# A change to a kernel

A Trainium2 kernel in raw Bass. Each change is traced through the code before it is run; then its result is given, and at the end why.

## The inputs

From the reference program:

~~~python
kernel_name = 'mk_metaformer_d1_conv_nhwc256_r4_3808c6'
~~~

The reference program's inputs, by name, type and shape:

~~~text
x: float32 [4, 32, 32, 64]
L0_conv_ln_g: float32 [64]
L0_conv_ln_b: float32 [64]
L0_conv_in_proj_w: float32 [256, 64]
L0_conv_conv_w: float32 [128, 4]
L0_conv_conv_b: float32 [128]
L0_conv_x_proj_w: float32 [36, 128]
L0_conv_dt_proj_w: float32 [128, 4]
L0_conv_dt_proj_b: float32 [128]
L0_conv_A_log: float32 [128, 16]
L0_conv_D: float32 [128]
L0_conv_out_proj_w: float32 [64, 128]
L0_conv_proj_w: float32 [64, 64]
L0_conv_proj_b: float32 [64]
L0_conv_skip_scale: float32 [1]
L0_ffn_gate_w: float32 [64, 8]
L0_ffn_gate_b: float32 [8]
L0_ffn_w1: float32 [8, 64, 256]
L0_ffn_b1: float32 [8, 256]
L0_ffn_w2: float32 [8, 256, 64]
L0_ffn_b2: float32 [8, 64]
~~~

## The kernel

This version passes the check below. Parts that the changes do not touch are left out, as marked.

~~~python
from contextlib import ExitStack
import concourse.bass as bass
from concourse import mybir
ALU = mybir.AluOpType
ACT = mybir.ActivationFunctionType
AX = mybir.AxisListType.X
F32 = mybir.dt.float32
BF16 = mybir.dt.bfloat16
I32 = mybir.dt.int32
P = 128
B, H, W, C = 4, 32, 32, 64
L = H * W
T = L // P
DI = 2 * C
N = 16
R = 4
TAPS = 4
HALF = 512
E, F = 8, 256
CAP = (B * L * 5 // 4 + E - 1) // E
ET = CAP // P
LN_C_EPS, LN_EPS = 1e-6, 1e-5
R_ONE, R_RES, R_PRB, R_ID, ROW = C, C + 1, 2 * C + 1, 2 * C + 2, 2 * C + 3
NOWHERE = 1 << 20
SENT = 16 * (T + 1)
class Chain:
    def __init__(self, eng, sem, turn, steps):
        self.eng, self.sem, self.base, self.steps, self.n = eng, sem, turn * steps, steps, 0
    def __call__(self, ins):
        self.n += 1
        assert self.n <= self.steps
        ins.then_inc(self.sem, 1)
        self.eng.wait_ge(self.sem, self.base + self.n)
    def end(self):
        assert self.n == self.steps, (self.n, self.steps)
def metaformer_layer(nc, x, ln_g, ln_b, in_proj_w, conv_w, conv_b, x_proj_w, dt_proj_w, dt_proj_b, A_log,
# ... lines 37 to 40 left out
    slots_dram = nc.dram_tensor("slots", (E * CAP, ROW), F32, kind="Internal").ap()
    with ExitStack() as ctx:
        def sb(name, shape, dt=F32):
            return ctx.enter_context(nc.sbuf_tensor(name, shape, dt))
        def sem(name):
            return ctx.enter_context(nc.semaphore(name))
        Bp = ctx.enter_context(nc.psum_tensor("Bp", [P, L], F32))
        Cp = ctx.enter_context(nc.psum_tensor("Cp", [P, L], F32))
        Yp = ctx.enter_context(nc.psum_tensor("Yp", [P, L], F32))
        M0 = ctx.enter_context(nc.psum_tensor("M0", [P, HALF], F32))
        M1 = ctx.enter_context(nc.psum_tensor("M1", [P, HALF], F32))
        ident = sb("ident", [P, P])
# ... lines 53 to 66 left out
        gcol = sb("gcol", [C, 1])
        bcol = sb("bcol", [C, 1])
        cw = sb("cw", [P, TAPS])
        cb = sb("cb", [P, 1])
# ... lines 71 to 73 left out
        dtb = sb("dtb", [P, 1])
# ... lines 75 to 79 left out
        pb = sb("pb", [1, C])
        last1 = sb("last1", [1, C + 1])
        gfold = sb("gfold", [C, C + 1])
        skcol = sb("skcol", [C, 1])
        skipI = sb("skipI", [C, C])
        gw = sb("gw", [C + 1, E])
        w1s = sb("w1s", [C, E, F])
        w2s = sb("w2s", [P, E, 2, C])
        b1r = sb("b1r", [2 * E, P])
        b1c = sb("b1c", [P, 2 * E])
# ... lines 90 to 99 left out
        PW = sb("PW", [C + 1, C])
# ... lines 101 to 107 left out
        fz = sb("fz", [P, B, T, C])
        skx = fz
        zt = sb("zt", [P, T, C + 1])
        xnT = sb("xnT", [P, L + 3])
# ... lines 112 to 117 left out
        dA = sb("dA", [P, 3, L])
        bx = sb("bx", [P, 2, L])
        h = sb("h", [P, 3, L])
        prod = sb("prod", [P, 4, L])
# ... lines 122 to 135 left out
        before = sb("before", [P, E, T + 1], BF16)
# ... lines 137 to 139 left out
        def within(buf, start, *dims):
            size = 1
            for d in dims:
                size *= d
            flat = buf[:, :, :].rearrange("p a l -> p (a l)")[:, start:start + size]
            names = "abcd"[:len(dims)]
            if len(dims) == 1:
                return flat
            return flat.rearrange(f"p ({' '.join(names)}) -> p {' '.join(names)}",
                                  **{k: d for k, d in zip(names[1:], dims[1:])})
        wi = within(dA, 0, 2, C)
# ... lines 151 to 153 left out
        rows3 = within(csb, 0, 3, ET, ROW)
        rows1 = within(bx, 0, 1, ET, ROW)
        xe = [rows4[:, i] for i in range(4)] + [rows3[:, i] for i in range(3)] + [rows1[:, 0]]
        xT = within(prod, 0, 2, CAP)[0:C]
        h0 = within(prod, 2 * CAP, 2, CAP)
        h1 = within(prod, 4 * CAP, 2, CAP)
        ye = within(dA, 0, 4, ET, C)
# ... lines 161 to 163 left out
        w_first, w_in, late_in = sem("w_first"), sem("w_in"), sem("late_in")
        pool_const, pool_init = sem("pool_const"), sem("pool_init")
        sel_done, taps_done = sem("sel_done"), sem("taps_done")
        conv_tr, conv_ev, w_fold, w_tr, w_ev, w_mm, w_ready, aneg_done, a_exp = map(
            sem, "conv_tr conv_ev w_fold w_tr w_ev w_mm w_ready aneg_done a_exp".split())
        n_sum, n_mean, n_xm, n_sq, n_var, n_rstd, n_z = map(sem, "n_sum n_mean n_xm n_sq n_var n_rstd n_z".split())
        (f_z, f_tr, f_top, f_bot, f_mx, f_xcr, f_mz, f_zr, f_silu, f_gate, f_sk, f_skx, f_bc, f_hi, f_rest, f_mid, f_lo, f_btr,
         f_parts, f_dt, f_am, f_ln, f_less, f_pick, f_log, f_delta, f_du) = map(sem, (
             "f_z f_tr f_top f_bot f_mx f_xcr f_mz f_zr f_silu f_gate f_sk f_skx f_bc f_hi f_rest f_mid f_lo f_btr "
             "f_parts f_dt f_am f_ln f_less f_pick f_log f_delta f_du").split())
        s_B, s_mul, s_dA, s_scan, s_C, s_ccp, s_pD, s_pP, s_sum = map(sem, (
            "s_B s_mul s_dA s_scan s_C s_ccp s_pD s_pP s_sum").split())
# ... lines 176 to 179 left out
        fill_done = sem("fill_done")
        e_in = [sem(f"e_in{e}") for e in range(E)]
        e_out = [sem(f"e_out{i}") for i in range(2)]
        e_tr, e_xT, e_up, e_h0, e_h1, e_dn, e_y, e_yo, e_dve, e_diff = map(sem, (
            "e_tr e_xT e_up e_h0 e_h1 e_dn e_y e_yo e_dve e_diff").split())
        def at(buf, b):
            return buf[:, bass.ds(b, 1), :].rearrange("p b l -> p (b l)")
        def at_half(buf, b, q):
            return buf[:, bass.ds(b, 1), q * HALF:(q + 1) * HALF].rearrange("p b l -> p (b l)")
        def at_tiles(buf, b):
            return buf[:, bass.ds(b, 1), :, :].rearrange("p b t c -> p (b t) c")
        def over(col, n):
            return col.unsqueeze(2).broadcast_to([P, col.shape[1], n])
        def first(b):
            return isinstance(b, int) and b == 0
        def tiles(psum, n, k=T):
            return psum.rearrange("p (t c) -> p t c", t=k)[:, :, 0:n]
        HB = [slice(0, HALF), slice(HALF, L)]
        def bank(f, stage, q):
            if not first(f):
                return M0[:, :]
            return {"norm": (M0[:, :], M1[:, :]), "conv": (Yp[:, HB[0]], Yp[:, HB[1]]),
                    "gate": (Cp[:, HB[0]], Cp[:, HB[1]]), "skip": (M0[:, :],),
                    "step": (Yp[:, HB[0]], Yp[:, HB[1]]), "rows": (M1[:, :],)}[stage][q]
        def rows_psum(f):
            return bank(f, "rows", 0)[:, 0:T * 2 * N].rearrange("p (t r) -> p t r", t=T)
        block = ctx.enter_context(nc.Block())
        M0b = M0[:, :].bitcast(BF16)
        @block.sync
        def _(sp):
            sp.dma_start(xs_in[:, 0], x_dram[0]).then_inc(x_first, 16)
            for dst, src in ((wi[:, :, :], in_proj_w.rearrange("(h p) c -> p h c", p=P)), (cw[:, :], conv_w)):
                sp.dma_start(dst, src).then_inc(w_first, 16)
            for dst, src in ((gcol[:, :], ln_g.unsqueeze(1)), (bcol[:, :], ln_b.unsqueeze(1)),
                             (cb[:, :], conv_b.unsqueeze(1)), (dtb[:, :], dt_proj_b.unsqueeze(1)),
                             (xbc[:, :], x_proj_w[R:R + 2 * N, :]), (xdt[:, :], x_proj_w[0:R, :]),
                             (dtw[:, :], dt_proj_w), (alog[:, :], A_log), (Dcol[:, :], D.unsqueeze(1)),
                             (wo[:, :], out_proj_w), (pw[:, :], proj_w), (pb[:, :], proj_b.unsqueeze(0)),
                             (skcol[:, :], skip_scale.unsqueeze(0).broadcast_to([C, 1])),
                             (b1r[:, :], b1.rearrange("e (h f) -> (e h) f", h=2))):
                sp.dma_start(dst, src).then_inc(w_in, 16)
            sp.dma_start(xs_in[:, 1:B], x_dram[1:B].rearrange("b p t c -> p b t c")).then_inc(x_rest, 16)
            for dst, src in ((gw[0:C, :], gate_w), (gw[C:C + 1, :], gate_b.unsqueeze(0)),
                             (w1s[:, :, :], w1.rearrange("e c f -> c e f")),
                             (w2s[:, :, :, :], w2.rearrange("e (h f) c -> f e h c", h=2)),
                             (b2s[:, :, :], b2.unsqueeze(0).broadcast_to([P, E, C]))):
                sp.dma_start(dst, src).then_inc(late_in, 16)
            sp.wait_ge(b_sent, 16 + SENT * B)
            for e in range(E):
                sp.dma_start(xe[e], slots_dram[e * CAP:(e + 1) * CAP, :].rearrange("(k p) r -> p k r", p=P)
                             ).then_inc(e_in[e], 16)
        @block.gpsimd
        def _(pool):
# ... lines 233 to 272 left out
            def rstd(link, s, var_sum, o):
                link(po.tensor_tensor(s[:, o, :], s[:, var_sum, :], invC[:, 0:T], ALU.mult))
                link(po.tensor_tensor(s[:, o + 1, :], s[:, o, :], eps5[:, :], ALU.add))
                link(po.tensor_tensor(s[:, o + 2, :], s[:, o + 1, :], mhalf[:, 0:T], ALU.pow))
            def input_norm(k, b0, b1):
                c, m = slice(b0 * T, b1 * T), (b1 - b0) * T
                z, xin = (buf[:, b0:b1].rearrange("p b t c -> p (b t) c") for buf in (fz, xs_in))
                pool.wait_ge(n_sum, k + 1)
                po.tensor_tensor(fs[:, 1, c], fs[:, 0, c], invC[:, 0:m], ALU.mult).then_inc(n_mean, 1)
                pool.wait_ge(n_mean, k + 1)
                po.tensor_tensor(z, xin, over(fs[:, 1, c], C), ALU.subtract).then_inc(n_xm, 1)
                pool.wait_ge(n_var, k + 1)
                link = Chain(pool, n_rstd, k, 3)
                link(po.tensor_tensor(fs[:, 3, c], fs[:, 2, c], in_scale[:, 0:m], ALU.mult))
                link(po.tensor_tensor(fs[:, 4, c], fs[:, 3, c], in_eps[:, 0:m], ALU.add))
                link(po.tensor_tensor(fs[:, 5, c], fs[:, 4, c], mhalf[:, 0:m], ALU.pow))
                link.end()
                po.tensor_tensor(z, z, over(fs[:, 5, c], C), ALU.mult).then_inc(n_z, 1)
            def scan(s, n):
                j = n // 2
                pool.wait_ge(s_ccp, 8 * s + j + 1)
                pool.wait_ge(s_scan, 16 * s + n + 1)
                if not (first(s) and j < 2):
                    pool.wait_ge(s_sum, 16 * s + n - 3)
                po.tensor_tensor(prod[:, 2 + j % 2, :], h[:, 1 + j % 2, :], csb[:, j % 2, :],
                                 ALU.mult).then_inc(s_pP, 1)
            def front(f, n):
                if n == 14:
                    pool.wait_ge(f_ln, f + 1)
                    po.tensor_tensor(tabs[:, :], yt_free[:, :], tabs[:, :], ALU.subtract).then_inc(f_less, 1)
            def back(g, n):
                if n in (3, 8):
                    k = 0 if n == 3 else 1
                    pool.wait_ge((b_sum, b_sum3)[k], g + 1)
                    o = 10 * k
                    link = Chain(pool, b_pool, 2 * g + k, 4)
                    link(po.tensor_tensor(bs[:, o + 1, :], bs[:, o, :], invC[:, 0:T], ALU.mult))
                    src = (y2[:, :, :], rows[:, :, R_RES:R_RES + C])[k]
                    po.tensor_tensor(bxm[:, :, :], src, over(bs[:, o + 1, :], C),
                                     ALU.subtract).then_inc((b_xm, b_xm3)[k], 1)
                    links[k] = link
                if n in (4, 10):
                    k = 0 if n == 4 else 1
                    o = 10 * k
                    pool.wait_ge((b_var, b_var3)[k], g + 1)
                    link = links[k]
                    rstd(link, bs, o + 2, o + 3)
                    link.end()
                    dst = (n2[:, :, 0:C], rows[:, :, 0:C])[k]
                    po.tensor_tensor(dst, bxm[:, :, :], over(bs[:, o + 5, :], C),
                                     ALU.mult).then_inc((b_n2, b_h3)[k], 1)
                if n == 16:
                    pool.wait_ge(b_idx, g + 1)
                    po.tensor_tensor(slot[:, :], chosen[:, :], zero[:, :], ALU.add)
                    pool.drain()
                    po.dma_start(out_dram[bass.ds(g, 1)].rearrange("b p t c -> p (b t) c"),
                                 rows[:, :, R_RES:R_RES + C]).then_inc(b_sent, 16)
                    for t in range(T):
                        po.indirect_dma_start(slots_dram[:, :], bass.IndirectOffsetOnAxis(ap=slot[:, t:t + 1], axis=0),
                                              rows[:, t, :], None, bounds_check=last_slot,
                                              oob_is_err=False).then_inc(b_sent, 16)
            links = [None, None]
            last_slot = po.to_reg(E * CAP - 1)
            input_norm(0, 0, 1)
            input_norm(1, 1, B)
            front(0, 14)
            def step(s, has_front, has_back):
                for n in range(16):
                    if has_back:
                        back(s - 1, n)
                    if has_front:
                        front(s + 1, n)
                    if n % 2:
                        scan(s, n)
                if has_back:
                    back(s - 1, 16)
# ... lines 349 to 364 left out
        def _(act):
            ac = nc.scalar
            def act_set():
                ac.preload_act_table_set("natural_log_exp_and_others")
            def front(f, n):
                if n in (1, 2):
                    q = n - 1
                    if first(f) and q == 0:
                        act.wait_ge(w_in, 16 * 14)
                    act.wait_ge(f_tr, 2 * f + q + 1)
                    ac.activation(xnT[0:C, 3 + q * HALF:3 + (q + 1) * HALF], bank(f, "norm", q)[0:C], ACT.Identity,
                                  bias=bcol[:, :], scale=gcol[:, :]).then_inc(f_top, 1)
                if first(f):
                    if n in (4, 5):
                        q = n - 4
                        act.wait_ge(f_mx, q + 1)
                        ac.activation(u[:, 0, HB[q]], bank(f, "conv", q), ACT.Silu, bias=cb[:, :])
                        ins = ac.activation(yt_free[:, HB[q]], bank(f, "conv", q), ACT.Silu, bias=cb[:, :])
# ... lines 383 to 392 left out
                else:
# ... lines 394 to 397 left out
                    if n in (6, 7):
                        q = n - 6
                        act.wait_ge(f_mz, 2 * f + q + 1)
                        ac.activation(at_half(sz, f, q), M0[:, :], ACT.Copy).then_inc(f_zr, 1)
                    if n == 7:
                        act.drain()
                        ac.activation(yt_free[:, :], at(u, f), ACT.Silu)
                        ac.activation(at(u, f), at(u, f), ACT.Silu).then_inc(f_silu, 1)
                        ac.activation(at(sz, f), at(sz, f), ACT.Silu).then_inc(f_gate, 1)
                        act_set()
                if n == 8:
                    act.wait_ge(f_sk, f + 1)
                    ac.activation(at_tiles(skx, f), tiles(bank(f, "skip", 0), C), ACT.Copy).then_inc(f_skx, 1)
                if n in (10, 11):
                    q = n - 10
                    act.wait_ge(f_dt, 2 * f + q + 1)
                    ac.activation(tabs[:, HB[q]], bank(f, "step", q), ACT.Abs, bias=dtb[:, :])
                    ac.activation(trel[:, HB[q]], bank(f, "step", q), ACT.Relu, bias=dtb[:, :]).then_inc(f_am, 1)
                if n == 11:
                    act.drain()
# ... lines 418 to 420 left out
                if n == 12:
# ... lines 422 to 425 left out
                    ac.activation(tabs[:, :], yt_free[:, :], ACT.Ln)
                    ac.activation(yt_free[:, :], yt_free[:, :], ACT.Copy, bias=-1.0).then_inc(f_ln, 1)
                if n == 14:
                    act.wait_ge(f_btr, f + 1)
                    ac.activation(at(parts, f), M0b[0:96, :], ACT.Copy).then_inc(f_parts, 1)
            def decay(s, n):
                if not (first(s) and n < 3):
                    act.wait_ge(s_scan, 16 * s + n - 2)
                ac.activation(dA[:, n % 3, :], delta[:, :], ACT.Exp, scale=aneg[:, n:n + 1]).then_inc(s_dA, 1)
            def scan(s, n):
                if n + 2 < 16:
                    decay(s, n + 2)
                if n % 2:
                    j = n // 2
                    act.wait_ge(s_C, 16 * s + n + 1)
                    if not (first(s) and j < 2):
                        act.wait_ge(s_pP, 8 * s + j - 1)
                    ac.activation(csb[:, j % 2, :], Cp[:, :], ACT.Copy).then_inc(s_ccp, 1)
            def back(g, n):
                if n in (3, 9):
                    k = n // 9
                    act.wait_ge((b_xm, b_xm3)[k], g + 1)
                    ac.activation((n2, rows)[k][:, :, 0:C], bxm[:, :, :], ACT.Square).then_inc((b_sq, b_sq3)[k], 1)
                if n in (5, 6, 11, 12):
                    k, q = n // 11, (n - 5) % 6
                    act.wait_ge((b_tr, b_tr3)[k], 2 * g + q + 1)
                    ac.activation(bT[:, HB[q]], M1[0:C + 1, :], ACT.Copy).then_inc((b_n2T, b_h3T)[k], 1)
                if n == 14:
                    act.wait_ge(b_ld, g + 1)
                    ac.activation(lex[:, :, :], ld[:, :, :], ACT.Exp).then_inc(b_ex, 1)
            ac.preload_act_table(ACT.Silu)
            def input_norm(k, b0, b1):
                act.wait_ge(n_xm, k + 1)
                ac.activation(squares[:, b0 * T:b1 * T, :], fz[:, b0:b1].rearrange("p b t c -> p (b t) c"),
                              ACT.Square).then_inc(n_sq, 1)
            input_norm(0, 0, 1)
            for n in range(8):
                front(0, n)
            ac.activation(aneg[:, :], alog[:, :], ACT.Exp).then_inc(a_exp, 1)
            input_norm(1, 1, B)
            for n in range(8, 16):
                front(0, n)
            act.wait_ge(aneg_done, 1)
            def step(s, has_front, has_back):
                act.wait_ge(f_delta, s + 1)
                decay(s, 0)
                decay(s, 1)
                for n in range(16):
                    scan(s, n)
                    if has_back:
                        back(s - 1, n)
                    if has_front:
                        front(s + 1, n)
# ... lines 479 to 484 left out
            def channels(e):
                act.wait_ge(e_tr, e + 1)
                if e >= 2:
                    act.wait_ge(e_up, 2 * (e - 1))
                ac.activation(xT[:, e % 2, :], Bp[0:C, 0:CAP], ACT.Copy).then_inc(e_xT, 1)
            channels(0)
            for e in range(E):
                act.wait_ge(e_up, 2 * e + 1)
                if e >= 2:
                    act.wait_ge(e_dn, e - 1)
                ac.activation(h0[:, e % 2, :], Cp[:, 0:CAP], ACT.Relu, bias=b1c[:, 2 * e:2 * e + 1]).then_inc(e_h0, 1)
                act.wait_ge(e_up, 2 * e + 2)
                ac.activation(h1[:, e % 2, :], Yp[:, 0:CAP], ACT.Relu,
                              bias=b1c[:, 2 * e + 1:2 * e + 2]).then_inc(e_h1, 1)
# ... lines 499 to 501 left out
        def _(pe):
            te_ = nc.tensor
            idn = ident[:, :]
            def conv_weights():
                pe.wait_ge(w_first, 16 * 2)
                pe.wait_ge(pool_const, 4)
                te_.transpose(Cp[0:C, 256:384], wi[:, 1, :], idn)
                pe.wait_ge(taps_done, 1)
                te_.transpose(Cp[:, 0:128], taps[:, 0:2, :].rearrange("p k c -> p (k c)"), idn)
                te_.transpose(Cp[:, 128:256], taps[:, 2:4, :].rearrange("p k c -> p (k c)"), idn).then_inc(conv_tr, 1)
            def other_weights():
                te_.transpose(Bp[:, 384:416], xbc[:, :], ident[0:2 * N, 0:2 * N])
                te_.transpose(Bp[0:R, 512:640], dtw[:, :], idn)
                te_.transpose(Bp[:, 640:704], wo[:, :], ident[0:C, 0:C])
                te_.transpose(Bp[0:C, 704:768], pw[:, :], ident[0:C, 0:C])
                te_.transpose(Bp[:, 768:784], b1r[:, :], ident[0:2 * E, 0:2 * E]).then_inc(w_tr, 1)
            def weight_products():
                pe.wait_ge(w_ev, 1)
                te_.matmul(Bp[:, 0:P], xdt[:, :], dtwT[:, :], start=True, stop=True)
                te_.matmul(Bp[0:C + 1, 784:784 + C], gfold[:, :], pwT[:, :], start=True, stop=False)
                te_.matmul(Bp[0:C + 1, 784:784 + C], last1[:, :], pb[:, :], start=False, stop=True).then_inc(w_mm, 1)
                pe.wait_ge(w_ready, 1)
            def front(f, n):
# ... lines 525 to 536 left out
                if n in (3, 4):
# ... lines 538 to 547 left out
                    te_.matmul(dst, tapB[:, :], xnT[:, 2 + q * HALF:2 + (q + 1) * HALF], start=False,
                               stop=True).then_inc(f_mx, 1)
                if n in (5, 6):
                    q = n - 5
                    if not first(f):
                        pe.wait_ge((f_xcr, f_zr)[q], 2 * f - q)
                    te_.matmul(bank(f, "gate", q), wzT[:, :], xnT[0:C, 3 + q * HALF:3 + (q + 1) * HALF], start=True,
                               stop=True).then_inc(f_mz, 1)
                if n == 7:
                    if first(f):
                        pe.wait_ge(w_fold, 1)
                    else:
                        pe.wait_ge(f_zr, 2 * f)
                    for t in range(T):
                        ins = te_.matmul(bank(f, "skip", 0)[:, t * C:(t + 1) * C], xnT[0:C, 3 + t * P:3 + (t + 1) * P], skipI[:, :],
                                         start=True, stop=True)
                    ins.then_inc(f_sk, 1)
                if n in (9, 10):
                    q = n - 9
                    if q == 0:
                        pe.wait_ge(f_silu, f + 1)
                    if not first(f):
                        if q == 0:
                            pe.wait_ge(f_skx, f + 1)
                        else:
                            pe.wait_ge(f_am, 2 * f + 1)
                    te_.matmul(bank(f, "step", q), wdt[:, :], at_half(u, f, q), start=True, stop=True).then_inc(f_dt, 1)
                if n == 11:
                    if not first(f):
# ... lines 577 to 587 left out
            def spread(dst, row, s, done):
                for q in range(2):
                    ins = te_.matmul(dst[:, HB[q]], sel[:, row, :], at_half(parts, s, q), start=True, stop=True)
                ins.then_inc(done, 1)
            def add_state(s, n):
                j = n // 2
                pe.wait_ge((s_pD, s_pP)[n % 2], 8 * s + j + 1)
                if n == 0 and not first(s):
                    pe.wait_ge(b_yt, s)
                for q in range(2):
                    ins = te_.matmul(Yp[:, HB[q]], idn, prod[:, 2 * (n % 2) + j % 2, HB[q]], start=(n == 0),
                                     stop=(n == 15), skip_group_check=True)
                ins.then_inc(s_sum, 1)
            def scan(s, n):
                j = n // 2
                if n < 15:
                    pe.wait_ge(s_mul, 16 * s + n + 1)
                    spread(Bp, n + 1, s, s_B)
                if n >= 2:
                    add_state(s, n - 2)
                if n < 15:
                    pe.wait_ge((s_pD, s_ccp)[n % 2], 8 * s + j + 1)
                    spread(Cp, N + n + 1, s, s_C)
            def back(g, n):
                if n == 1:
                    pe.wait_ge(b_yg, g + 1)
                    for t in range(T):
                        ins = te_.matmul(M1[:, t * C:(t + 1) * C], yt[:, t * P:(t + 1) * P], woT[:, :], start=True,
                                         stop=True)
                    ins.then_inc(b_op, 1)
                if n in (4, 5, 10, 11):
                    k, q = n // 10, (n - 4) % 6
                    if q == 0:
                        pe.wait_ge((b_n2, b_h3)[k], g + 1)
                        pe.wait_ge((b_y2, b_t1)[k], g + 1)
                    else:
                        pe.wait_ge((b_n2T, b_h3T)[k], 2 * g + 1)
                    src = (n2, rows)[k]
                    for t in range(4):
                        ins = te_.transpose(M1[0:C + 1, t * P:(t + 1) * P], src[:, 4 * q + t, 0:C + 1], idn)
                    ins.then_inc((b_tr, b_tr3)[k], 1)
                if n == 6:
                    pe.wait_ge(b_n2T, 2 * g + 2)
                    for t in range(T):
                        ins = te_.matmul(M1[:, t * C:(t + 1) * C], bT[:, t * P:(t + 1) * P], PW[:, :], start=True,
                                         stop=True)
                    ins.then_inc(b_pr, 1)
                if n == 12:
                    pe.wait_ge(late_in, 16 * 5)
                    pe.wait_ge(b_h3T, 2 * g + 2)
                    for t in range(T):
                        ins = te_.matmul(M1[:, t * E:(t + 1) * E], bT[:, t * P:(t + 1) * P], gw[:, :], start=True,
                                         stop=True)
                    ins.then_inc(b_gate, 1)
                if n == 14:
                    pe.wait_ge(b_oh, g + 1)
                    te_.matmul(M1[:, T * E:2 * T * E], tri[:, :], oh[:, :, 1:T + 1], start=True, stop=False,
                               skip_group_check=True)
                    te_.matmul(M1[:, T * E:2 * T * E], ones[:, :], before[:, :, 0:T], start=False, stop=True,
                               skip_group_check=True).then_inc(b_pos, 1)
            conv_weights()
            for n in range(7):
                front(0, n)
            pe.wait_ge(w_fold, 1)
            other_weights()
            front(0, 7)
            weight_products()
            for n in range(9, 14):
                front(0, n)
            pe.wait_ge(sel_done, 1)
            def step(s, has_front, has_back):
                pe.wait_ge(f_parts, s + 1)
                if has_back:
                    pe.wait_ge(s_mul, 16 * s)
                spread(Bp, 0, s, s_B)
                if has_back:
                    pe.wait_ge(s_ccp, 8 * s)
                spread(Cp, N, s, s_C)
                if has_back:
                    add_state(s - 1, 14)
                    add_state(s - 1, 15)
                for n in range(16):
                    scan(s, n)
                    if has_back:
                        back(s - 1, n)
                    if has_front:
                        front(s + 1, n)
                if has_back:
                    back(s - 1, 16)
            step(0, True, False)
            with pe.Fori(1, B - 1) as s:
# ... lines 679 to 684 left out
            def turn(e):
                pe.wait_ge(e_in[e], 16)
                if e:
                    pe.wait_ge(e_xT, e)
                for k in range(ET):
                    ins = te_.transpose(Bp[0:C, k * P:(k + 1) * P], xe[e][:, k, 0:C], idn)
                ins.then_inc(e_tr, 1)
            def up(e):
                pe.wait_ge(e_xT, e + 1)
                for k, dst in enumerate((Cp, Yp)):
                    if e:
                        pe.wait_ge((e_h0, e_h1)[k], e)
                    for c in (slice(0, HALF), slice(HALF, CAP)):
                        ins = te_.matmul(dst[:, c], w1s[:, e, k * P:(k + 1) * P], xT[:, e % 2, c], start=True,
                                         stop=True)
                    ins.then_inc(e_up, 1)
            def down(e):
                pe.wait_ge(e_h0, e + 1)
                pe.wait_ge(e_h1, e + 1)
                if e >= 2:
                    pe.wait_ge(e_y, e - 1)
                for k in range(ET):
                    for i, hid in enumerate((h0, h1)):
                        ins = te_.matmul((M0, M1)[e % 2][:, k * C:(k + 1) * C], hid[:, e % 2, k * P:(k + 1) * P],
                                         w2s[:, e, i, :], start=(i == 0), stop=(i == 1))
                ins.then_inc(e_dn, 1)
            turn(0)
            up(0)
            turn(1)
            for e in range(E):
                if e + 1 < E:
                    up(e + 1)
                if e + 2 < E:
                    turn(e + 2)
                down(e)
        @block.vector
        def _(dve):
            ve = nc.vector
            X = mybir.AxisListType.X
            def input_sum(k, c):
                dve.wait_ge((x_first, x_rest)[k], 16)
                ve.reduce_sum(fs[:, 0, c], xs_in[:, :, :, :].rearrange("p b t c -> p (b t) c")[:, c, :],
                              X).then_inc(n_sum, 1)
            def input_squares(k, c):
                dve.wait_ge(n_sq, k + 1)
                ve.reduce_sum(fs[:, 2, c], squares[:, c, :], X).then_inc(n_var, 1)
            def normed_tiles(f):
                dve.wait_ge(n_z, 1 if first(f) else 2)
                ve.tensor_copy(zt[:, :, 0:C], at_tiles(fz, f)).then_inc(f_z, 1)
            def front(f, n):
                if n in (2, 3):
                    q = n - 2
                    dve.wait_ge(f_top, 2 * f + q + 1)
                    ve.tensor_copy(xnT[C:P, 2 + q * HALF:2 + (q + 1) * HALF],
                                   xnT[0:C, 3 + q * HALF:3 + (q + 1) * HALF]).then_inc(f_bot, 1)
                if n == 12:
                    dve.wait_ge(f_hi, f + 1)
                    ve.tensor_tensor(rest[:, :, :], rows_psum(f), bc[:, :, 0, :], ALU.subtract).then_inc(f_rest, 1)
                    dve.wait_ge(f_rest, f + 1)
                    ve.tensor_copy(bc[:, :, 1, :], rest[:, :, :]).then_inc(f_mid, 1)
                    dve.wait_ge(f_mid, f + 1)
                    ve.tensor_tensor(bc[:, :, 2, :], rest[:, :, :], bc[:, :, 1, :], ALU.subtract).then_inc(f_lo, 1)
                if n == 15:
                    dve.wait_ge(f_less, f + 1)
                    ve.tensor_scalar(small[:, :], at(du, f), 2.0 ** -10, None, ALU.is_lt)
                    dve.drain()
                    ve.copy_predicated(tabs[:, :], small[:, :], te[:, :]).then_inc(f_pick, 1)
                    dve.wait_ge(f_pick, f + 1)
                    ve.tensor_tensor(te[:, :], at(du, f), tabs[:, :], ALU.subtract).then_inc(f_log, 1)
                    dve.wait_ge(f_log, f + 1)
                    if not first(f):
                        dve.wait_ge(s_dA, 16 * f)
                    ve.tensor_tensor(delta[:, :], te[:, :], trel[:, :], ALU.add).then_inc(f_delta, 1)
                    dve.wait_ge(f_delta, f + 1)
                    ve.tensor_tensor(at(du, f), delta[:, :], at(u, f), ALU.mult).then_inc(f_du, 1)
            def drive(s, n):
                dve.wait_ge(s_B, 16 * s + n + 1)
                ve.tensor_tensor(bx[:, n % 2, :], Bp[:, :], at(du, s), ALU.mult).then_inc(s_mul, 1)
            def scan(s, n):
                j, own = n // 2, n % 2 == 0
                hb = h[:, 0 if own else 1 + j % 2, :]
                if not own and not (first(s) and j < 2):
                    dve.wait_ge(s_pP, 8 * s + j - 1)
                dve.wait_ge(s_mul, 16 * s + n + 1)
                dve.wait_ge(s_dA, 16 * s + n + 1)
                ve.tensor_tensor_scan(hb, dA[:, n % 3, :], bx[:, n % 2, :], 0.0, ALU.mult, ALU.add).then_inc(s_scan, 1)
                if n + 1 < 16:
                    drive(s, n + 1)
                if own:
                    dve.wait_ge(s_scan, 16 * s + n + 1)
                    dve.wait_ge(s_C, 16 * s + n + 1)
                    if not (first(s) and j < 2):
                        dve.wait_ge(s_sum, 16 * s + n - 3)
                    ve.tensor_tensor(prod[:, j % 2, :], Cp[:, :], hb, ALU.mult).then_inc(s_pD, 1)
            def back(g, n):
# ... lines 780 to 825 left out
                if n == 15:
# ... lines 827 to 840 left out
                    link.end()
                    ve.tensor_tensor(chosen[:, :], bs[:, 26, :], bs[:, 25, :], ALU.add).then_inc(b_idx, 1)
            one, rest_of_x = slice(0, T), slice(T, B * T)
            input_sum(0, one)
            dve.wait_ge(w_first, 16 * 2)
            for k in range(TAPS):
                ins = ve.tensor_scalar(taps[:, k, :], wi[:, 0, :], cw[:, k:k + 1], None, ALU.mult)
            ins.then_inc(taps_done, 1)
# ... lines 849 to 853 left out
            normed_tiles(0)
            front(0, 2)
            front(0, 3)
            dve.wait_ge(w_in, 16 * 14)
            dve.wait_ge(pool_const, 4)
            ve.tensor_scalar(gfold[:, 0:C], ident[0:C, 0:C], gcol[:, :], None, ALU.mult)
            ve.tensor_copy(gfold[:, C:C + 1], bcol[:, :])
            ve.tensor_copy(identb[:, :], ident[:, :])
            ve.tensor_scalar(skipI[:, :], ident[0:C, 0:C], skcol[:, :], None, ALU.mult).then_inc(w_fold, 1)
            dve.wait_ge(w_tr, 1)
            for dst, src in ((bcT[:, :], Bp[:, 384:416]), (dtwT[:, :], Bp[0:R, 512:640]), (woT[:, :], Bp[:, 640:704]),
                             (pwT[:, :], Bp[0:C, 704:768]), (b1c[:, :], Bp[:, 768:784])):
                ins = ve.tensor_copy(dst, src)
            ins.then_inc(w_ev, 1)
            dve.wait_ge(w_mm, 1)
            ve.tensor_copy(wdt[:, :], Bp[:, 0:P])
            ve.tensor_copy(PW[:, :], Bp[0:C + 1, 784:784 + C]).then_inc(w_ready, 1)
            input_sum(1, rest_of_x)
            ve.tensor_copy(sel[:, :, :], sel1[:, :].unsqueeze(2).broadcast_to([96, 2 * N, P])).then_inc(sel_done, 1)
            dve.wait_ge(a_exp, 1)
            ve.tensor_scalar(aneg[:, :], aneg[:, :], -1.0, None, ALU.mult).then_inc(aneg_done, 1)
            input_squares(1, rest_of_x)
            for n in range(4, 16):
                front(0, n)
            def step(s, has_front, has_back):
                if has_front:
                    normed_tiles(s + 1)
                dve.wait_ge(f_du, s + 1)
                drive(s, 0)
                for n in range(16):
                    scan(s, n)
                    if has_back:
                        back(s - 1, n)
                    if has_front:
                        front(s + 1, n)
                if has_back:
                    back(s - 1, 16)
# ... lines 891 to 893 left out
            step(B - 1, False, True)
            for n in range(17):
                back(B - 1, n)
            dve.wait_ge(late_in, 16 * 5)
            for e in range(E):
                link = Chain(dve, e_dve, e, 5)
                y, cl, ok, diff = (ye[:, i] for i in range(4))
                dve.wait_ge(e_dn, e + 1)
                ve.tensor_tensor(y, tiles((M0, M1)[e % 2][:, 0:ET * C], C, ET),
                                 b2s[:, e, :].unsqueeze(1).broadcast_to([P, ET, C]), ALU.add).then_inc(e_y, 1)
                dve.wait_ge(e_y, e + 1)
                link(ve.tensor_tensor(y, y, xe[e][:, :, R_PRB:R_PRB + 1].broadcast_to([P, ET, C]), ALU.mult))
                ve.tensor_tensor(diff, y, y, ALU.subtract).then_inc(e_diff, 1)
# ... lines 907 to 917 left out
_INS = ['x', 'L0_conv_ln_g', 'L0_conv_ln_b', 'L0_conv_in_proj_w', 'L0_conv_conv_w', 'L0_conv_conv_b',
# ... lines 919 to 921 left out
_OUTS = [((4, 32, 32, 64), 'float32')]
def kernel(**inputs):
# ... lines 924 to 929 left out
    for name in _INS:
        a = _np.ascontiguousarray(inputs[name])
        arrays[f"in_{name}_dram"] = a
        args.append(nc.dram_tensor(f"in_{name}_dram", a.shape, _mybir.dt.from_np(a.dtype), kind="ExternalInput").ap())
    for i, (shape, dtype) in enumerate(_OUTS):
        dt = _mybir.dt.from_np(_np.dtype(dtype))
        args.append(nc.dram_tensor(f"out_{i}_dram", shape, dt, kind="ExternalOutput").ap())
# ... lines 937 to 941 left out
~~~

## The check

Each version is built for the chip and then run in the instruction-level simulator with its race detector on. The run must end, and the outputs must be finite and agree with the reference within bounds. A version can fail by a data race, a semaphore race, a deadlock, NaN or inf, wrong values, a read of memory that it has not written, or a refusal by the build. The simulator fills memory that was never written with NaN and refuses most reads of bytes that still belong to an earlier tile.

## Change 1, to the kernel above

~~~diff
--- before.py
+++ after.py
@@ -80,10 +80,11 @@
         pb = sb("pb", [1, C])
         last1 = sb("last1", [1, C + 1])
         gfold = sb("gfold", [C, C + 1])
-        skcol = sb("skcol", [C, 1])
-        skipI = sb("skipI", [C, C])
+        skcol = sb("skcol", [P, 1])
+        gskip = sb("gskip", [P, C])
+        bskip = sb("bskip", [P, C])
         gw = sb("gw", [C + 1, E])
-        w1s = sb("w1s", [C, E, F])
+        w1s = sb("w1s", [P, E, F])
         w2s = sb("w2s", [P, E, 2, C])
         b1r = sb("b1r", [2 * E, P])
         b1c = sb("b1c", [P, 2 * E])
@@ -154,7 +155,7 @@
         rows3 = within(csb, 0, 3, ET, ROW)
         rows1 = within(bx, 0, 1, ET, ROW)
         xe = [rows4[:, i] for i in range(4)] + [rows3[:, i] for i in range(3)] + [rows1[:, 0]]
-        xT = within(prod, 0, 2, CAP)[0:C]
+        xT = within(prod, 0, 2, CAP)
         h0 = within(prod, 2 * CAP, 2, CAP)
         h1 = within(prod, 4 * CAP, 2, CAP)
         ye = within(dA, 0, 4, ET, C)
@@ -167,9 +168,9 @@
         conv_tr, conv_ev, w_fold, w_tr, w_ev, w_mm, w_ready, aneg_done, a_exp = map(
             sem, "conv_tr conv_ev w_fold w_tr w_ev w_mm w_ready aneg_done a_exp".split())
         n_sum, n_mean, n_xm, n_sq, n_var, n_rstd, n_z = map(sem, "n_sum n_mean n_xm n_sq n_var n_rstd n_z".split())
-        (f_z, f_tr, f_top, f_bot, f_mx, f_xcr, f_mz, f_zr, f_silu, f_gate, f_sk, f_skx, f_bc, f_hi, f_rest, f_mid, f_lo, f_btr,
+        (f_z, f_tr, f_top, f_bot, f_mx, f_xcr, f_mz, f_zr, f_silu, f_gate, f_skx, f_bc, f_hi, f_rest, f_mid, f_lo, f_btr,
          f_parts, f_dt, f_am, f_ln, f_less, f_pick, f_log, f_delta, f_du) = map(sem, (
-             "f_z f_tr f_top f_bot f_mx f_xcr f_mz f_zr f_silu f_gate f_sk f_skx f_bc f_hi f_rest f_mid f_lo f_btr "
+             "f_z f_tr f_top f_bot f_mx f_xcr f_mz f_zr f_silu f_gate f_skx f_bc f_hi f_rest f_mid f_lo f_btr "
              "f_parts f_dt f_am f_ln f_less f_pick f_log f_delta f_du").split())
         s_B, s_mul, s_dA, s_scan, s_C, s_ccp, s_pD, s_pP, s_sum = map(sem, (
             "s_B s_mul s_dA s_scan s_C s_ccp s_pD s_pP s_sum").split())
@@ -180,8 +181,8 @@
         fill_done = sem("fill_done")
         e_in = [sem(f"e_in{e}") for e in range(E)]
         e_out = [sem(f"e_out{i}") for i in range(2)]
-        e_tr, e_xT, e_up, e_h0, e_h1, e_dn, e_y, e_yo, e_dve, e_diff = map(sem, (
-            "e_tr e_xT e_up e_h0 e_h1 e_dn e_y e_yo e_dve e_diff").split())
+        e_zero, e_tr, e_xT, e_up, e_h0, e_h1, e_dn, e_y, e_yo, e_dve, e_diff = map(sem, (
+            "e_zero e_tr e_xT e_up e_h0 e_h1 e_dn e_y e_yo e_dve e_diff").split())
         def at(buf, b):
             return buf[:, bass.ds(b, 1), :].rearrange("p b l -> p (b l)")
         def at_half(buf, b, q):
@@ -199,7 +200,7 @@
             if not first(f):
                 return M0[:, :]
             return {"norm": (M0[:, :], M1[:, :]), "conv": (Yp[:, HB[0]], Yp[:, HB[1]]),
-                    "gate": (Cp[:, HB[0]], Cp[:, HB[1]]), "skip": (M0[:, :],),
+                    "gate": (Cp[:, HB[0]], Cp[:, HB[1]]),
                     "step": (Yp[:, HB[0]], Yp[:, HB[1]]), "rows": (M1[:, :],)}[stage][q]
         def rows_psum(f):
             return bank(f, "rows", 0)[:, 0:T * 2 * N].rearrange("p (t r) -> p t r", t=T)
@@ -208,19 +209,22 @@
         @block.sync
         def _(sp):
             sp.dma_start(xs_in[:, 0], x_dram[0]).then_inc(x_first, 16)
-            for dst, src in ((wi[:, :, :], in_proj_w.rearrange("(h p) c -> p h c", p=P)), (cw[:, :], conv_w)):
+            for dst, src in ((wi[:, :, :], in_proj_w.rearrange("(h p) c -> p h c", p=P)), (cw[:, :], conv_w),
+                             (gcol[:, :], ln_g.unsqueeze(1)), (bcol[:, :], ln_b.unsqueeze(1)),
+                             (cb[:, :], conv_b.unsqueeze(1))):
                 sp.dma_start(dst, src).then_inc(w_first, 16)
-            for dst, src in ((gcol[:, :], ln_g.unsqueeze(1)), (bcol[:, :], ln_b.unsqueeze(1)),
-                             (cb[:, :], conv_b.unsqueeze(1)), (dtb[:, :], dt_proj_b.unsqueeze(1)),
+            for dst, src in ((dtb[:, :], dt_proj_b.unsqueeze(1)),
                              (xbc[:, :], x_proj_w[R:R + 2 * N, :]), (xdt[:, :], x_proj_w[0:R, :]),
                              (dtw[:, :], dt_proj_w), (alog[:, :], A_log), (Dcol[:, :], D.unsqueeze(1)),
                              (wo[:, :], out_proj_w), (pw[:, :], proj_w), (pb[:, :], proj_b.unsqueeze(0)),
-                             (skcol[:, :], skip_scale.unsqueeze(0).broadcast_to([C, 1])),
+                             (skcol[:, :], skip_scale.unsqueeze(0).broadcast_to([P, 1])),
+                             (gskip[:, :], ln_g.unsqueeze(0).broadcast_to([P, C])),
+                             (bskip[:, :], ln_b.unsqueeze(0).broadcast_to([P, C])),
                              (b1r[:, :], b1.rearrange("e (h f) -> (e h) f", h=2))):
                 sp.dma_start(dst, src).then_inc(w_in, 16)
             sp.dma_start(xs_in[:, 1:B], x_dram[1:B].rearrange("b p t c -> p b t c")).then_inc(x_rest, 16)
             for dst, src in ((gw[0:C, :], gate_w), (gw[C:C + 1, :], gate_b.unsqueeze(0)),
-                             (w1s[:, :, :], w1.rearrange("e c f -> c e f")),
+                             (w1s[0:C, :, :], w1.rearrange("e c f -> c e f")),
                              (w2s[:, :, :, :], w2.rearrange("e (h f) c -> f e h c", h=2)),
                              (b2s[:, :, :], b2.unsqueeze(0).broadcast_to([P, E, C]))):
                 sp.dma_start(dst, src).then_inc(late_in, 16)
@@ -297,7 +301,16 @@
                 po.tensor_tensor(prod[:, 2 + j % 2, :], h[:, 1 + j % 2, :], csb[:, j % 2, :],
                                  ALU.mult).then_inc(s_pP, 1)
             def front(f, n):
-                if n == 14:
+                if n == 2:
+                    if first(f):
+                        pool.wait_ge(f_z, 1)
+                        pool.wait_ge(w_fold, 1)
+                    po.tensor_tensor(at_tiles(fz, f), at_tiles(fz, f), gskip[:, :].unsqueeze(1).broadcast_to([P, T, C]),
+                                     ALU.mult)
+                    pool.drain()
+                    po.tensor_tensor(at_tiles(skx, f), at_tiles(fz, f), bskip[:, :].unsqueeze(1).broadcast_to([P, T, C]),
+                                     ALU.add).then_inc(f_skx, 1)
+                if n == 13:
                     pool.wait_ge(f_ln, f + 1)
                     po.tensor_tensor(tabs[:, :], yt_free[:, :], tabs[:, :], ALU.subtract).then_inc(f_less, 1)
             def back(g, n):
@@ -335,7 +348,8 @@
             last_slot = po.to_reg(E * CAP - 1)
             input_norm(0, 0, 1)
             input_norm(1, 1, B)
-            front(0, 14)
+            front(0, 2)
+            front(0, 13)
             def step(s, has_front, has_back):
                 for n in range(16):
                     if has_back:
@@ -370,7 +384,7 @@
                 if n in (1, 2):
                     q = n - 1
                     if first(f) and q == 0:
-                        act.wait_ge(w_in, 16 * 14)
+                        act.wait_ge(w_first, 16 * 5)
                     act.wait_ge(f_tr, 2 * f + q + 1)
                     ac.activation(xnT[0:C, 3 + q * HALF:3 + (q + 1) * HALF], bank(f, "norm", q)[0:C], ACT.Identity,
                                   bias=bcol[:, :], scale=gcol[:, :]).then_inc(f_top, 1)
@@ -405,9 +419,6 @@
                         ac.activation(at(u, f), at(u, f), ACT.Silu).then_inc(f_silu, 1)
                         ac.activation(at(sz, f), at(sz, f), ACT.Silu).then_inc(f_gate, 1)
                         act_set()
-                if n == 8:
-                    act.wait_ge(f_sk, f + 1)
-                    ac.activation(at_tiles(skx, f), tiles(bank(f, "skip", 0), C), ACT.Copy).then_inc(f_skx, 1)
                 if n in (10, 11):
                     q = n - 10
                     act.wait_ge(f_dt, 2 * f + q + 1)
@@ -429,8 +440,10 @@
                     act.wait_ge(f_btr, f + 1)
                     ac.activation(at(parts, f), M0b[0:96, :], ACT.Copy).then_inc(f_parts, 1)
             def decay(s, n):
-                if not (first(s) and n < 3):
+                if n >= 3:
                     act.wait_ge(s_scan, 16 * s + n - 2)
+                elif not first(s):
+                    act.wait_ge(s_scan, 16 * s - (15 - n) % 3)
                 ac.activation(dA[:, n % 3, :], delta[:, :], ACT.Exp, scale=aneg[:, n:n + 1]).then_inc(s_dA, 1)
             def scan(s, n):
                 if n + 2 < 16:
@@ -461,6 +474,7 @@
             input_norm(0, 0, 1)
             for n in range(8):
                 front(0, n)
+            act.wait_ge(w_in, 16 * 13)
             ac.activation(aneg[:, :], alog[:, :], ACT.Exp).then_inc(a_exp, 1)
             input_norm(1, 1, B)
             for n in range(8, 16):
@@ -486,7 +500,7 @@
                 act.wait_ge(e_tr, e + 1)
                 if e >= 2:
                     act.wait_ge(e_up, 2 * (e - 1))
-                ac.activation(xT[:, e % 2, :], Bp[0:C, 0:CAP], ACT.Copy).then_inc(e_xT, 1)
+                ac.activation(xT[0:C, e % 2, :], Bp[0:C, 0:CAP], ACT.Copy).then_inc(e_xT, 1)
             channels(0)
             for e in range(E):
                 act.wait_ge(e_up, 2 * e + 1)
@@ -503,7 +517,7 @@
             te_ = nc.tensor
             idn = ident[:, :]
             def conv_weights():
-                pe.wait_ge(w_first, 16 * 2)
+                pe.wait_ge(w_first, 16 * 5)
                 pe.wait_ge(pool_const, 4)
                 te_.transpose(Cp[0:C, 256:384], wi[:, 1, :], idn)
                 pe.wait_ge(taps_done, 1)
@@ -553,22 +567,13 @@
                         pe.wait_ge((f_xcr, f_zr)[q], 2 * f - q)
                     te_.matmul(bank(f, "gate", q), wzT[:, :], xnT[0:C, 3 + q * HALF:3 + (q + 1) * HALF], start=True,
                                stop=True).then_inc(f_mz, 1)
-                if n == 7:
-                    if first(f):
-                        pe.wait_ge(w_fold, 1)
-                    else:
-                        pe.wait_ge(f_zr, 2 * f)
-                    for t in range(T):
-                        ins = te_.matmul(bank(f, "skip", 0)[:, t * C:(t + 1) * C], xnT[0:C, 3 + t * P:3 + (t + 1) * P], skipI[:, :],
-                                         start=True, stop=True)
-                    ins.then_inc(f_sk, 1)
                 if n in (9, 10):
                     q = n - 9
                     if q == 0:
                         pe.wait_ge(f_silu, f + 1)
                     if not first(f):
                         if q == 0:
-                            pe.wait_ge(f_skx, f + 1)
+                            pe.wait_ge(f_zr, 2 * f)
                         else:
                             pe.wait_ge(f_am, 2 * f + 1)
                     te_.matmul(bank(f, "step", q), wdt[:, :], at_half(u, f, q), start=True, stop=True).then_inc(f_dt, 1)
@@ -599,14 +604,14 @@
                                      stop=(n == 15), skip_group_check=True)
                 ins.then_inc(s_sum, 1)
             def scan(s, n):
-                j = n // 2
                 if n < 15:
                     pe.wait_ge(s_mul, 16 * s + n + 1)
                     spread(Bp, n + 1, s, s_B)
                 if n >= 2:
                     add_state(s, n - 2)
+            def scan_end(s, n):
                 if n < 15:
-                    pe.wait_ge((s_pD, s_ccp)[n % 2], 8 * s + j + 1)
+                    pe.wait_ge((s_pD, s_ccp)[n % 2], 8 * s + n // 2 + 1)
                     spread(Cp, N + n + 1, s, s_C)
             def back(g, n):
                 if n == 1:
@@ -650,7 +655,6 @@
                 front(0, n)
             pe.wait_ge(w_fold, 1)
             other_weights()
-            front(0, 7)
             weight_products()
             for n in range(9, 14):
                 front(0, n)
@@ -672,6 +676,7 @@
                         back(s - 1, n)
                     if has_front:
                         front(s + 1, n)
+                    scan_end(s, n)
                 if has_back:
                     back(s - 1, 16)
             step(0, True, False)
@@ -708,14 +713,17 @@
                         ins = te_.matmul((M0, M1)[e % 2][:, k * C:(k + 1) * C], hid[:, e % 2, k * P:(k + 1) * P],
                                          w2s[:, e, i, :], start=(i == 0), stop=(i == 1))
                 ins.then_inc(e_dn, 1)
+            pe.wait_ge(e_zero, 1)
             turn(0)
             up(0)
             turn(1)
-            for e in range(E):
+            down(0)
+            up(1)
+            for e in range(1, E):
+                if e + 1 < E:
+                    turn(e + 1)
                 if e + 1 < E:
                     up(e + 1)
-                if e + 2 < E:
-                    turn(e + 2)
                 down(e)
         @block.vector
         def _(dve):
@@ -744,7 +752,7 @@
                     ve.tensor_copy(bc[:, :, 1, :], rest[:, :, :]).then_inc(f_mid, 1)
                     dve.wait_ge(f_mid, f + 1)
                     ve.tensor_tensor(bc[:, :, 2, :], rest[:, :, :], bc[:, :, 1, :], ALU.subtract).then_inc(f_lo, 1)
-                if n == 15:
+                if n == 14:
                     dve.wait_ge(f_less, f + 1)
                     ve.tensor_scalar(small[:, :], at(du, f), 2.0 ** -10, None, ALU.is_lt)
                     dve.drain()
@@ -841,8 +849,9 @@
                     link.end()
                     ve.tensor_tensor(chosen[:, :], bs[:, 26, :], bs[:, 25, :], ALU.add).then_inc(b_idx, 1)
             one, rest_of_x = slice(0, T), slice(T, B * T)
+            ve.memset(w1s[C:P, :, :], 0.0)
             input_sum(0, one)
-            dve.wait_ge(w_first, 16 * 2)
+            dve.wait_ge(w_first, 16 * 5)
             for k in range(TAPS):
                 ins = ve.tensor_scalar(taps[:, k, :], wi[:, 0, :], cw[:, k:k + 1], None, ALU.mult)
             ins.then_inc(taps_done, 1)
@@ -854,12 +863,14 @@
             normed_tiles(0)
             front(0, 2)
             front(0, 3)
-            dve.wait_ge(w_in, 16 * 14)
+            dve.wait_ge(w_in, 16 * 13)
             dve.wait_ge(pool_const, 4)
             ve.tensor_scalar(gfold[:, 0:C], ident[0:C, 0:C], gcol[:, :], None, ALU.mult)
             ve.tensor_copy(gfold[:, C:C + 1], bcol[:, :])
             ve.tensor_copy(identb[:, :], ident[:, :])
-            ve.tensor_scalar(skipI[:, :], ident[0:C, 0:C], skcol[:, :], None, ALU.mult).then_inc(w_fold, 1)
+            ve.tensor_scalar(gskip[:, :], gskip[:, :], skcol[:, :], None, ALU.mult)
+            ve.tensor_scalar(bskip[:, :], bskip[:, :], skcol[:, :], None, ALU.mult).then_inc(w_fold, 1)
+            input_sum(1, rest_of_x)
             dve.wait_ge(w_tr, 1)
             for dst, src in ((bcT[:, :], Bp[:, 384:416]), (dtwT[:, :], Bp[0:R, 512:640]), (woT[:, :], Bp[:, 640:704]),
                              (pwT[:, :], Bp[0:C, 704:768]), (b1c[:, :], Bp[:, 768:784])):
@@ -868,7 +879,6 @@
             dve.wait_ge(w_mm, 1)
             ve.tensor_copy(wdt[:, :], Bp[:, 0:P])
             ve.tensor_copy(PW[:, :], Bp[0:C + 1, 784:784 + C]).then_inc(w_ready, 1)
-            input_sum(1, rest_of_x)
             ve.tensor_copy(sel[:, :, :], sel1[:, :].unsqueeze(2).broadcast_to([96, 2 * N, P])).then_inc(sel_done, 1)
             dve.wait_ge(a_exp, 1)
             ve.tensor_scalar(aneg[:, :], aneg[:, :], -1.0, None, ALU.mult).then_inc(aneg_done, 1)
@@ -876,10 +886,10 @@
             for n in range(4, 16):
                 front(0, n)
             def step(s, has_front, has_back):
+                dve.wait_ge(f_du, s + 1)
+                drive(s, 0)
                 if has_front:
                     normed_tiles(s + 1)
-                dve.wait_ge(f_du, s + 1)
-                drive(s, 0)
                 for n in range(16):
                     scan(s, n)
                     if has_back:
@@ -894,6 +904,7 @@
             step(B - 1, False, True)
             for n in range(17):
                 back(B - 1, n)
+            ve.memset(xT[C:P, :, :], 0.0).then_inc(e_zero, 1)
             dve.wait_ge(late_in, 16 * 5)
             for e in range(E):
                 link = Chain(dve, e_dve, e, 5)
~~~

### Trace

1. Hunks in order.
 - `skcol` goes from C to P rows; `skipI` goes away; `gskip` and `bskip` [P, C] arrive; `w1s` goes from C to P rows.
 - `xT` keeps all 128 rows of `prod`; semaphore `f_sk` goes, `e_zero` comes.
 - `bank` loses "skip". DMAs: `gcol`, `bcol`, `cb` move from `w_in` to `w_first`; `gskip`, `bskip` join `w_in`; `w1s` loads rows 0:C.
 - Pool gets `front(f, 2)` (skip in place in `fz`); its `f_less` stage moves from 14 to 13.
 - ACT: wait values, stage 8 gone, `decay` waits rewritten, `xT[0:C]`.
 - PE: `w_first` 80; stage 7 gone; `f_zr` replaces `f_skx` at stage 9; Cp spread moved to `scan_end`; `e_zero` wait; expert order.
 - DVE: stage 15 becomes 14; two memsets; `gskip`/`bskip` scaling; `input_sum(1)` earlier; `normed_tiles` after `drive(s, 0)`.

2. DMA counts. `w_first`: wi, cw, gcol, bcol, cb = 5, waited as 80 on DVE, PE and ACT. `w_in`: dtb, xbc, xdt, dtw, alog, Dcol, wo, pw, pb, skcol, gskip, bskip, b1r = 13, waited as 208. Any smaller value would be unsafe, as the Trainium skill's DMA page says that only the full count means the data landed; both waits take the full total. An unseen `16 * 14` in the left-out Pool lines cannot be judged.

3. Does ACT read a weight before its load? Stages 1 and 2 use `gcol`, `bcol`; stages 4 and 5 use `cb`: all under `w_first`. `alog` and, at stage 10, `dtb` come after `act.wait_ge(w_in, 16 * 13)`. PE's `other_weights` follows `w_fold`, which DVE raises after its own `w_in` wait. Covered.

4. New Pool arithmetic. Old: skip scale times (z*g + b), through `xnT`. New: z*(g*s) + (b*s), with s in `skcol` on all 128 rows. Channels lie on the free axis of `fz`, and `gskip` is [P, C] broadcast over T, so the layout matches. Pool operands are all SBUF. `pool.drain()` separates the in-place multiply from the add, and both use the same partitions.

5. Could Pool overwrite `fz[f]` before DVE's `normed_tiles(f)` has read it? For f = 0, `pool.wait_ge(f_z, 1)` closes it. For f = s+1 there is no direct wait. Pool at n = 1 runs `scan(s, 1)`, which waits `s_scan` 16s+2. On DVE that increment belongs to `scan(s, 1)`, issued after `normed_tiles(s + 1)`, and the skill calls the VectorE queue strict FIFO. With s = 0 the value is 2, with s = 2 it is 34; each lies after the copy. Pool's own earlier write of `fz[1:4]` is covered too, because `normed_tiles` waited `n_z` 2.

6. Is the new `skx` complete before `back` reads it? The back lines are partly left out. On the printed ones, Pool issues the add at stage 2, and later `f_less` at 13; DVE waits `f_less` in front 14 of the same f, before any `back(f)`. An order exists.

7. PSUM M0 without the skip stage. At stage 9 M0 was last read by ACT's gate copy. `f_zr` rises only in the non-first branch as printed: f = 1 ends at 2, f = 3 at 6. The wait is `2 * f`, and the removed skip used that same value before writing M0. The removed `w_fold` wait at f = 0 survives in `pe.wait_ge(w_fold, 1)` before `other_weights`. The last `xnT` reader is now the gate matmul, whose `f_mz` ACT waits on.

8. DVE front at 14. `f_delta` no longer implies that `scan(s-1, 15)` is done, so `decay` must say so. n = 0: 16s - 15%3 = 16s, and slot 0 was last read by n = 15. n = 1: 16s - 2, slot 1 by n = 13. n = 2: 16s - 1, slot 2 by n = 14. All exact. Overwriting `delta` waits `s_dA` 16f; ACT's sixteenth decay is issued in its stage 13 and needs only DVE's scan 12. No cycle.

9. Does `f_less` at Pool stage 13 block? Pool waits `f_ln` from ACT stage 12, which needs ACT's own `f_am` and the `f_dt` of PE stages 9 and 10. Pool's `scan(s, 13)` now follows, and its product is needed only by PE's add_state(13) at stage 15. DVE at 14 needs `s_C` 16s+15 from PE's `scan_end(13)`, and `s_sum` 16s+11 from PE stage 12. Nothing waits backwards.

10. `scan_end`: can PE stall in back or front at n on work that needs the Cp spread for n+1? That spread gives `s_C` 16s+n+2, first awaited by DVE or ACT at stage n+1. The printed PE waits concern stage n or earlier: stage 1 of front follows ACT stage 1, stage 10 needs ACT's first `f_am` of stage 10, back 6 needs ACT 6, back 10 needs Pool 10, back 12 needs ACT 12. `drive(s, n+1)` needs `s_B` from PE `scan(n)`, still before. Producers of `b_yg`, `b_oh` are in left-out lines. On the printed lines no ring appears.

11. DVE step start: `drive(s, 0)` needs `s_B` 16s+1, which PE raises after `f_parts` without `f_z`. `normed_tiles` behind it is then reached. Earlier `input_sum(1)` needs only `x_rest`, a plain DMA; Pool's `input_norm(1)` follows and then `front(0, 2)`, whose `w_fold` is already up.

12. Expert contraction over 128 rows. `w1s[C:P]` is zeroed by DVE at the start; the DMA touches rows 0:64 only. `xT[C:P]`, flat 0 to 1280 of `prod` with CAP = 640, is zeroed after the last `back`, and `e_zero` reaches PE before `up(0)`. FIFO order puts the first memset before that increment. Was `prod[0]` or `[1]` still read by PE's add_state? The final `back` uses finished Yp sums, so the sums precede it, though its wait line is left out. Both memsets start at partition 64 with 64 rows.

13. Expert order: turn0, up0, turn1, down0, up1, then turn(e+1), up(e+1), down(e). down0 waits `e_h0`, `e_h1` 1, met by ACT e = 0 after `e_up` 2. up1 needs `e_xT` 2, from `channels(1)` after `e_tr` 2. e = 1: turn2 needs `e_xT` 2; up2 needs `e_xT` 3 and `e_h0` 2, from ACT e = 1. ACT e = 2 waits `e_dn` 1, already given. down2 waits `e_y` 1. e = 6: up7 needs `e_xT` 8; ACT e = 6 waits `e_dn` 5, from down4. e = 7: only down7, with `e_y` 6. The place where ACT calls `channels(e + 1)` is left out, but after h1 it fits.

14. Space: `skipI` gave 256 bytes per partition, `gskip` plus `bskip` take 512; C-row tensors already reserved all partitions. Growth 256 bytes; the total cannot be formed. The semaphore count is unchanged.

15. Weighing: no printed line fails. The riskiest new access is Pool's in-place write of `fz[s+1]` without a direct `f_z` wait, closed by `pool.wait_ge(s_scan, 16 * s + n + 1)` at n = 1 after the DVE reorder. The remaining doubt is in left-out back waits and the late Cp spread. The forecast is a pass.

Verdict before the run: it passes the check (chance of passing: 84 in 100).

### Result

The version passed the check.

## Why change 1 passed

A near version failed with a data race:

~~~text
RaceCondition: Single-core race (core 0)
WRITE(dA) without proper synchronization with prior op READ(dA) which is DVE instruction #88, but this WRITE is only synchronized with DVE instructions through #86.
Prior Instruction I-2338 : DVE TensorScalarPtr wait:S[s_dA]>=16 out=[dt.float32@h_set+2048:[[3072, 128], [1, 1024]]] in=[dt.float32@dA_set:[[3072, 128], [1, 1024]], 0, dt.float32@bx_set+1024:[[2048, 128], [1, 1024]]] op0=AluOpType.mult reverse0=False op1=AluOpType.add reverse1=False apply_transpose=False is_tensor_scalar_addr=False is_scalar_tensor_tensor=True is_tensor_tensor_scan=True negate_second_output=False  update:S[s_scan]++1
[cut]
~~~

From that version to this one:

~~~diff
--- before.py
+++ after.py
@@ -441,6 +441,8 @@
                     ac.activation(at(parts, f), M0b[0:96, :], ACT.Copy).then_inc(f_parts, 1)
             def decay(s, n):
-                if not (first(s) and n < 3):
+                if n >= 3:
                     act.wait_ge(s_scan, 16 * s + n - 2)
+                elif not first(s):
+                    act.wait_ge(s_scan, 16 * s - (15 - n) % 3)
                 ac.activation(dA[:, n % 3, :], delta[:, :], ACT.Exp, scale=aneg[:, n:n + 1]).then_inc(s_dA, 1)
             def scan(s, n):
~~~

The place most likely to break is the reuse of `dA` slot 0 across steps. `decay(s, 0)` writes the slot that scan 15 of step s-1 read last, since 15 % 3 = 0.

Before the change, `decay` waited for only 16s - 2 at n = 0, which is scan 13. The gap was covered by `act.wait_ge(f_delta, s + 1)`: DVE raised `f_delta` in stage 15, behind scan 15 on its queue. With `if n == 14:` it is raised ahead of scan 15, so that cover is gone.

The near version kept the old count. Its message names as the earlier read a scan that waits `s_dA` 16 and reads `dA` at offset 0 and `bx` at 1024: scan 15 of step 0, DVE #88. The write is synchronised only through #86. The writer's line is cut; it is likely `decay(1, 0)`, and #86 likely the `f_delta` add.

`act.wait_ge(s_scan, 16 * s - (15 - n) % 3)` gives 16s, 16s - 2 and 16s - 1 for n = 0, 1, 2: exactly scans 15, 13 and 14. The old counts for n = 1 and 2, 16s - 1 and 16s, were already enough. The deciding rule, that an overwrite by another engine needs proper synchronization with the last reader, comes from the message; the counts come from the code.

The trace in hindsight. Step 8 decided it: "f_delta no longer implies that `scan(s-1, 15)` is done", followed by the three slot counts, which recount correctly. Step 15 instead ranks another access as riskiest, though the near run failed on `dA`.



Step 10's "stage 1 of front follows ACT stage 1" rests on left-out PE lines; the `back` order in steps 6 and 12 and the call of `channels(e + 1)` in step 13 rest on other left-out lines. The pass settles, for the simulator, the doubts about the left-out `back` waits and the late Cp spread; it settles nothing about the chip.

To carry over. When a signal is raised earlier in one engine's queue, list the instructions it used to follow there, and check that each wait that leaned on that order now counts the last reader of every rotating slot, here n % 3 across the step boundary.
